# Per-half completion semaphores for the embedding gathers, and the wait that guards reuse of the shared top-MLP PSUM bank

A Trainium2 kernel in raw Bass, reviewed for correctness before it was run.

## The reference

~~~python
import numpy as np
import jax
import jax.numpy as jnp
def _softmax(x, axis=-1):
    return jax.nn.softmax(x, axis=axis)
def _gelu(x):
    return jax.nn.gelu(x, approximate=True)
def _silu(x):
    return jax.nn.silu(x)
def _sigmoid(x):
    return jax.nn.sigmoid(x)
def _layernorm(x, axis=-1, eps=1e-05):
    m = jnp.mean(x, axis=axis, keepdims=True)
    v = jnp.var(x, axis=axis, keepdims=True)
    return (x - m) / jnp.sqrt(v + eps)
def _scatter_add(tgt, idx, src, axis=0):
    return tgt.at[idx].add(src)
def _segment_sum(src, seg, n):
    return jax.ops.segment_sum(src, seg, n)
kernel_name = 'mk_dlrm_tower_d1_rec_r8_a25f33'
def setup_inputs(seed: int=0):
    np.random.seed(seed)
    _w = jnp.asarray
    def _rec_inputs():
        import jax
        import jax.numpy as jnp
        _tk = jax.random.key(seed)
        dense_ctx = jax.random.normal(jax.random.fold_in(_tk, 190), (512, 16), jnp.float32)
        ids = jnp.stack([jax.random.randint(jax.random.fold_in(_tk, 200 + f), (512,), 0, v, jnp.int32) for f, v in enumerate([125000, 125000, 125000, 1250, 1000, 12500, 12500, 12500, 1250, 1250, 1000, 1250, 1250, 1000, 1250, 1250, 1000, 1250, 1250, 1000, 1250, 1250, 1250, 1250, 1250, 12500, 1250, 12500, 12500, 1250, 12500, 1250])], axis=1)
        tbl_0 = 0.05 * jax.random.normal(jax.random.fold_in(_tk, 500 + 0), (125000, 64), jnp.float32)
        tbl_1 = 0.05 * jax.random.normal(jax.random.fold_in(_tk, 500 + 1), (125000, 64), jnp.float32)
        tbl_2 = 0.05 * jax.random.normal(jax.random.fold_in(_tk, 500 + 2), (125000, 64), jnp.float32)
        tbl_3 = 0.05 * jax.random.normal(jax.random.fold_in(_tk, 500 + 3), (1250, 64), jnp.float32)
        tbl_4 = 0.05 * jax.random.normal(jax.random.fold_in(_tk, 500 + 4), (1000, 64), jnp.float32)
        tbl_5 = 0.05 * jax.random.normal(jax.random.fold_in(_tk, 500 + 5), (12500, 64), jnp.float32)
        tbl_6 = 0.05 * jax.random.normal(jax.random.fold_in(_tk, 500 + 6), (12500, 64), jnp.float32)
        tbl_7 = 0.05 * jax.random.normal(jax.random.fold_in(_tk, 500 + 7), (12500, 64), jnp.float32)
        tbl_8 = 0.05 * jax.random.normal(jax.random.fold_in(_tk, 500 + 8), (1250, 64), jnp.float32)
        tbl_9 = 0.05 * jax.random.normal(jax.random.fold_in(_tk, 500 + 9), (1250, 64), jnp.float32)
        tbl_10 = 0.05 * jax.random.normal(jax.random.fold_in(_tk, 500 + 10), (1000, 64), jnp.float32)
        tbl_11 = 0.05 * jax.random.normal(jax.random.fold_in(_tk, 500 + 11), (1250, 64), jnp.float32)
        tbl_12 = 0.05 * jax.random.normal(jax.random.fold_in(_tk, 500 + 12), (1250, 64), jnp.float32)
        tbl_13 = 0.05 * jax.random.normal(jax.random.fold_in(_tk, 500 + 13), (1000, 64), jnp.float32)
        tbl_14 = 0.05 * jax.random.normal(jax.random.fold_in(_tk, 500 + 14), (1250, 64), jnp.float32)
        tbl_15 = 0.05 * jax.random.normal(jax.random.fold_in(_tk, 500 + 15), (1250, 64), jnp.float32)
        tbl_16 = 0.05 * jax.random.normal(jax.random.fold_in(_tk, 500 + 16), (1000, 64), jnp.float32)
        tbl_17 = 0.05 * jax.random.normal(jax.random.fold_in(_tk, 500 + 17), (1250, 64), jnp.float32)
        tbl_18 = 0.05 * jax.random.normal(jax.random.fold_in(_tk, 500 + 18), (1250, 64), jnp.float32)
        tbl_19 = 0.05 * jax.random.normal(jax.random.fold_in(_tk, 500 + 19), (1000, 64), jnp.float32)
        tbl_20 = 0.05 * jax.random.normal(jax.random.fold_in(_tk, 500 + 20), (1250, 64), jnp.float32)
        tbl_21 = 0.05 * jax.random.normal(jax.random.fold_in(_tk, 500 + 21), (1250, 64), jnp.float32)
        tbl_22 = 0.05 * jax.random.normal(jax.random.fold_in(_tk, 500 + 22), (1250, 64), jnp.float32)
        tbl_23 = 0.05 * jax.random.normal(jax.random.fold_in(_tk, 500 + 23), (1250, 64), jnp.float32)
        tbl_24 = 0.05 * jax.random.normal(jax.random.fold_in(_tk, 500 + 24), (1250, 64), jnp.float32)
        tbl_25 = 0.05 * jax.random.normal(jax.random.fold_in(_tk, 500 + 25), (12500, 64), jnp.float32)
        tbl_26 = 0.05 * jax.random.normal(jax.random.fold_in(_tk, 500 + 26), (1250, 64), jnp.float32)
        tbl_27 = 0.05 * jax.random.normal(jax.random.fold_in(_tk, 500 + 27), (12500, 64), jnp.float32)
        tbl_28 = 0.05 * jax.random.normal(jax.random.fold_in(_tk, 500 + 28), (12500, 64), jnp.float32)
        tbl_29 = 0.05 * jax.random.normal(jax.random.fold_in(_tk, 500 + 29), (1250, 64), jnp.float32)
        tbl_30 = 0.05 * jax.random.normal(jax.random.fold_in(_tk, 500 + 30), (12500, 64), jnp.float32)
        tbl_31 = 0.05 * jax.random.normal(jax.random.fold_in(_tk, 500 + 31), (1250, 64), jnp.float32)
        _rk = jax.random.fold_in(_tk, 7)
        W_top1 = 0.0606339 * jax.random.normal(jax.random.fold_in(_tk, 801), (272, 512), jnp.float32)
        W_top2 = 0.0441942 * jax.random.normal(jax.random.fold_in(_tk, 802), (512, 256), jnp.float32)
        W_top3 = 0.0625 * jax.random.normal(jax.random.fold_in(_tk, 803), (256, 1), jnp.float32)
        b_top1 = jnp.zeros((512,), jnp.float32)
        b_top2 = jnp.zeros((256,), jnp.float32)
        return (dense_ctx, ids, tbl_0, tbl_1, tbl_2, tbl_3, tbl_4, tbl_5, tbl_6, tbl_7, tbl_8, tbl_9, tbl_10, tbl_11, tbl_12, tbl_13, tbl_14, tbl_15, tbl_16, tbl_17, tbl_18, tbl_19, tbl_20, tbl_21, tbl_22, tbl_23, tbl_24, tbl_25, tbl_26, tbl_27, tbl_28, tbl_29, tbl_30, tbl_31, W_top1, b_top1, W_top2, b_top2, W_top3)
    dense_ctx, ids, tbl_0, tbl_1, tbl_2, tbl_3, tbl_4, tbl_5, tbl_6, tbl_7, tbl_8, tbl_9, tbl_10, tbl_11, tbl_12, tbl_13, tbl_14, tbl_15, tbl_16, tbl_17, tbl_18, tbl_19, tbl_20, tbl_21, tbl_22, tbl_23, tbl_24, tbl_25, tbl_26, tbl_27, tbl_28, tbl_29, tbl_30, tbl_31, W_top1, b_top1, W_top2, b_top2, W_top3 = _rec_inputs()
    def _L0_rec_setup():
        import jax, jax.numpy as jnp
        import numpy as np
        NUM_COLS = 32
        EMBED_DIM = 64
        LAYER_DIMS = [128, 128]
        BATCH = 1024
        def _cin_layer(X, prev_x, W, b):
            bsz, m, d = X.shape
            h = prev_x.shape[1]
            x_i = jnp.einsum('bmd,bhd->bmhd', X, prev_x).reshape(bsz, m * h, d)
            x_i = jnp.einsum('oc,bcd->bod', W, x_i) + b[None, :, None]
            return x_i
        key = jax.random.key(seed)
        k_x, k_w0, k_w1 = jax.random.split(key, 3)
        X = jax.random.normal(k_x, (BATCH, NUM_COLS, EMBED_DIM), dtype=jnp.float32)
        in0 = NUM_COLS * NUM_COLS
        in1 = NUM_COLS * LAYER_DIMS[0]
        W0 = jax.random.normal(k_w0, (LAYER_DIMS[0], in0), dtype=jnp.float32) * (1.0 / np.sqrt(in0))
        b0 = jnp.zeros((LAYER_DIMS[0],), dtype=jnp.float32)
        W1 = jax.random.normal(k_w1, (LAYER_DIMS[1], in1), dtype=jnp.float32) * (1.0 / np.sqrt(in1))
        b1 = jnp.zeros((LAYER_DIMS[1],), dtype=jnp.float32)
        return {'X': X, 'W0': W0, 'b0': b0, 'W1': W1, 'b1': b1}
    _L0_rec_all = _L0_rec_setup()
    _L0_rec_in = {k: v for k, v in _L0_rec_all.items() if k in ('W0', 'b0', 'W1', 'b1')}
    del _L0_rec_all
    return {'dense_ctx': dense_ctx, 'ids': ids, 'tbl_0': tbl_0, 'tbl_1': tbl_1, 'tbl_2': tbl_2, 'tbl_3': tbl_3, 'tbl_4': tbl_4, 'tbl_5': tbl_5, 'tbl_6': tbl_6, 'tbl_7': tbl_7, 'tbl_8': tbl_8, 'tbl_9': tbl_9, 'tbl_10': tbl_10, 'tbl_11': tbl_11, 'tbl_12': tbl_12, 'tbl_13': tbl_13, 'tbl_14': tbl_14, 'tbl_15': tbl_15, 'tbl_16': tbl_16, 'tbl_17': tbl_17, 'tbl_18': tbl_18, 'tbl_19': tbl_19, 'tbl_20': tbl_20, 'tbl_21': tbl_21, 'tbl_22': tbl_22, 'tbl_23': tbl_23, 'tbl_24': tbl_24, 'tbl_25': tbl_25, 'tbl_26': tbl_26, 'tbl_27': tbl_27, 'tbl_28': tbl_28, 'tbl_29': tbl_29, 'tbl_30': tbl_30, 'tbl_31': tbl_31, 'W_top1': W_top1, 'b_top1': b_top1, 'W_top2': W_top2, 'b_top2': b_top2, 'W_top3': W_top3, 'L0_rec_W0': _L0_rec_in['W0'], 'L0_rec_b0': _L0_rec_in['b0'], 'L0_rec_W1': _L0_rec_in['W1'], 'L0_rec_b1': _L0_rec_in['b1']}
def reference(dense_ctx, ids, tbl_0, tbl_1, tbl_2, tbl_3, tbl_4, tbl_5, tbl_6, tbl_7, tbl_8, tbl_9, tbl_10, tbl_11, tbl_12, tbl_13, tbl_14, tbl_15, tbl_16, tbl_17, tbl_18, tbl_19, tbl_20, tbl_21, tbl_22, tbl_23, tbl_24, tbl_25, tbl_26, tbl_27, tbl_28, tbl_29, tbl_30, tbl_31, W_top1, b_top1, W_top2, b_top2, W_top3, L0_rec_W0, L0_rec_b0, L0_rec_W1, L0_rec_b1):
    import jax
    import jax.numpy as jnp
    def _L0_rec_ref(X, W0, b0, W1, b1):
        import jax, jax.numpy as jnp
        import numpy as np
        NUM_COLS = 32
        EMBED_DIM = 64
        LAYER_DIMS = [128, 128]
        BATCH = 1024
        def _cin_layer(X, prev_x, W, b):
            bsz, m, d = X.shape
            h = prev_x.shape[1]
            x_i = jnp.einsum('bmd,bhd->bmhd', X, prev_x).reshape(bsz, m * h, d)
            x_i = jnp.einsum('oc,bcd->bod', W, x_i) + b[None, :, None]
            return x_i
        prev_x = X
        cin_outs = []
        for W, b in ((W0, b0), (W1, b1)):
            x_i = _cin_layer(X, prev_x, W, b)
            cin_outs.append(x_i.sum(axis=2))
            prev_x = x_i
        return jnp.concatenate(cin_outs, axis=1)
    e = jnp.stack([tbl_0[ids[:, 0]], tbl_1[ids[:, 1]], tbl_2[ids[:, 2]], tbl_3[ids[:, 3]], tbl_4[ids[:, 4]], tbl_5[ids[:, 5]], tbl_6[ids[:, 6]], tbl_7[ids[:, 7]], tbl_8[ids[:, 8]], tbl_9[ids[:, 9]], tbl_10[ids[:, 10]], tbl_11[ids[:, 11]], tbl_12[ids[:, 12]], tbl_13[ids[:, 13]], tbl_14[ids[:, 14]], tbl_15[ids[:, 15]], tbl_16[ids[:, 16]], tbl_17[ids[:, 17]], tbl_18[ids[:, 18]], tbl_19[ids[:, 19]], tbl_20[ids[:, 20]], tbl_21[ids[:, 21]], tbl_22[ids[:, 22]], tbl_23[ids[:, 23]], tbl_24[ids[:, 24]], tbl_25[ids[:, 25]], tbl_26[ids[:, 26]], tbl_27[ids[:, 27]], tbl_28[ids[:, 28]], tbl_29[ids[:, 29]], tbl_30[ids[:, 30]], tbl_31[ids[:, 31]]], axis=1)
    z = _L0_rec_ref(e, L0_rec_W0, L0_rec_b0, L0_rec_W1, L0_rec_b1)
    z = z.reshape(z.shape[0], -1)
    h = jnp.concatenate([z, dense_ctx], axis=1)
    h = jnp.maximum(h @ W_top1 + b_top1, 0.0)
    h = jnp.maximum(h @ W_top2 + b_top2, 0.0)
    y = h @ W_top3
    return y
_drawn_inputs = setup_inputs
def setup_inputs(seed=0):
    import zlib
    import numpy as np
    out = dict(_drawn_inputs(seed))
    spreads = {'b_top1': (0.0, 1.364),
     'b_top2': (0.0, 0.551),
     'L0_rec_b0': (0.0, 0.1),
     'L0_rec_b1': (0.0, 0.1)}
    factors = {'tbl_0': 8.0,
     'tbl_1': 8.0,
     'tbl_2': 8.0,
     'tbl_3': 8.0,
     'tbl_4': 8.0,
     'tbl_5': 8.0,
     'tbl_6': 8.0,
     'tbl_7': 8.0,
     'tbl_8': 8.0,
     'tbl_9': 8.0,
     'tbl_10': 8.0,
     'tbl_11': 8.0,
     'tbl_12': 8.0,
     'tbl_13': 8.0,
     'tbl_14': 8.0,
     'tbl_15': 8.0,
     'tbl_16': 8.0,
     'tbl_17': 8.0,
     'tbl_18': 8.0,
     'tbl_19': 8.0,
     'tbl_20': 8.0,
     'tbl_21': 8.0,
     'tbl_22': 8.0,
     'tbl_23': 8.0,
     'tbl_24': 8.0,
     'tbl_25': 8.0,
     'tbl_26': 8.0,
     'tbl_27': 8.0,
     'tbl_28': 8.0,
     'tbl_29': 8.0,
     'tbl_30': 8.0,
     'tbl_31': 8.0,
     'L0_rec_W0': 8.0,
     'L0_rec_W1': 5.645,
     'dense_ctx': 3.35}
    for name, (base, spread) in spreads.items():
        noise = np.random.default_rng([zlib.crc32(name.encode()), seed]).standard_normal(out[name].shape)
        drawn = base * np.exp(spread * noise) if base else spread * noise
        out[name] = jnp.asarray(drawn.astype(out[name].dtype))
    for name, factor in factors.items():
        out[name] = (out[name] * factor).astype(out[name].dtype)
    return out
~~~

## The kernel before

This version failed with a semaphore race:

~~~text
SemaphoreRace: PE (I-524) waits for semaphore $114 gathered0 >= 64, which can be met by Pool (I-82) (incremented it to 16), Pool (I-85) (incremented it to 32), Pool (I-88) (incremented it to 48), Pool (I-91) (incremented it to 64) and also by Pool (I-94) (incremented it to 80), Pool (I-97) (incremented it to 96), Pool (I-100) (incremented it to 112), Pool (I-103) (incremented it to 128): on hardware the wait may pass after either.
~~~

~~~python
import concourse.bass as bass
from concourse import mybir
from contextlib import ExitStack
import numpy as np
B = 512
M = 32
D = 64
O = 128
HALF = M // 2
SHIFTS = 4
LAST = 4
PAIRS = SHIFTS * HALF + LAST
GRAM = HALF // 2
COLS = PAIRS + GRAM + 1
VCOLS = PAIRS + 1
UNIT = 32
SUB = UNIT // 2
GROUP = 8
UNITS = 4
CHUNK = UNIT * UNITS
CHUNKS = B // CHUNK
ALL = CHUNKS * UNITS
PER_GATHER = 128 // M
TILES = UNIT // PER_GATHER
BLOCKS = [(u, 2) for u in range(0, ALL - 2, 2)] + [(ALL - 2, 1), (ALL - 1, 1)]
TOP1, TOP2 = 512, 256
DENSE = 16
BANK = 512
W1_PARTS = (0, 2, 8, 16, 24, 32)
def build(nc, table, ids, base, w1t, w0p, w0x, w0g, cin_b, top1, top1d, top2, top3, b_top, dense, out):
    F32, I32 = mybir.dt.float32, mybir.dt.int32
    ALU, ACT = mybir.AluOpType, mybir.ActivationFunctionType
    with ExitStack() as ctx:
        def sb(name, cols, dt=F32):
            return ctx.enter_context(nc.sbuf_tensor(name, [128, cols], dt))
        def sem(name):
            return ctx.enter_context(nc.semaphore(name))
        def at(t, col, dims, part=0, parts=128):
            row = t[:, :].ap[0][0]
            return bass.AP(t[:, :].tensor, part * row + col, [[row, parts]] + dims)
        t_sb = sb("t_sb", 2 * COLS * CHUNK)
        coef = sb("coef", VCOLS * O)
        coef_t_at = COLS * CHUNK
        rows = sb("rows", UNITS * TILES * D)
        prod = [sb(f"prod{n}", SUB // 2 * 4 * COLS) for n in range(4)]
        xx = [sb(f"xx{n}", SUB * 2 * M) for n in range(2)]
        w1_sb = sb("w1_sb", M * O)
        w0p_sb = sb("w0p_sb", 4 * VCOLS)
        w0x_sb = sb("w0x_sb", 2 * 2 * HALF * HALF)
        w0g_sb = w0x_sb
        ident = sb("ident", 128)
        stack = [sb(f"stack{n}", UNIT * n) for n in (1, 2)]
        acc_sb = [sb(f"acc_sb{n}", 2 * O) for n in range(2)]
        hid1 = [sb(f"hid1_{n}", TOP1) for n in range(2)]
        hid2 = [sb(f"hid2_{n}", TOP2) for n in range(2)]
        y_sb = sb("y_sb", B)
        cin_bias = sb("cin_bias", 4)
        top_bias = sb("top_bias", 6)
        top3_sb = sb("top3_sb", 2)
        idx = sb("idx", ALL * TILES, I32)
        cross = coef
        pair_in, cross_in, base_in = 0, 2 * 4 * VCOLS, 2 * 4 * VCOLS + 4 * HALF * HALF
        ids_in = base_in + idx.shape[1]
        top1_at, top1d_at = 0, 2 * TOP1
        top2_at = top1d_at + TOP1
        dense_at = top2_at + 4 * TOP2
        z_at = dense_at + B
        psum = ctx.enter_context(nc.psum_tensor("psum", [128, 8 * BANK], F32))
        def bank(n, col=0, cols=BANK, part=0, parts=128):
            return psum[part:part + parts, n * BANK + col:n * BANK + col + cols]
        XT = (0, 6)
        ACC = 1
        TG = 2
        TOP = 7
        ACC_BANK = [ACC] * (len(BLOCKS) - 2) + [TOP, XT[0]]
        Z_BANK = [TOP] * (len(BLOCKS) - 3) + [ACC, XT[1], XT[1]]
        C_BANKS = (TOP, ACC, TG, TG + 1)
        W_BANKS = (TG, TG + 1, TG + 2, TG + 3, ACC, TOP)
        ids_in_sb = sem("ids_in_sb")
        w0p_in_sb, w0x_in_sb = sem("w0p_in_sb"), sem("w0x_in_sb")
        w1_in_sb = [sem(f"w1_in_sb{n}") for n in range(len(W1_PARTS) - 1)]
        small_in_sb = sem("small_in_sb")
        top_in_sb = sem("top_in_sb")
        w0g_in_sb = sem("w0g_in_sb")
        idx_ready = sem("idx_ready")
        ident_zero, ident_ready = sem("ident_zero"), sem("ident_ready")
        gathered = [sem(f"gathered{s}") for s in range(UNITS)]
        xt_done = sem("xt_done")
        xx_ready = sem("xx_ready")
        gram_ready = sem("gram_ready")
        prod_ready = sem("prod_ready")
        fills_ready = sem("fills_ready")
        w0_ready = sem("w0_ready")
        bias_ready = sem("bias_ready")
        t_done = sem("t_done")
        t_copied = [sem(f"t_copied{p}") for p in range(2)]
        block_done = sem("block_done")
        acc_copied = sem("acc_copied")
        z_done, z_copied = sem("z_done"), sem("z_copied")
        stack_ready = sem("stack_ready")
        u_done = sem("u_done")
        u_copied = [sem(f"u_copied{n}") for n in range(2)]
        fold_step = sem("fold_step")
        coef_tr = sem("coef_tr")
        coef_ready = [sem(f"coef_ready{n}") for n in range(2)]
        l1_done, l1_ready = sem("l1_done"), sem("l1_ready")
        l2_done, l2_ready = sem("l2_done"), sem("l2_ready")
        l3_done, l3_ready = sem("l3_done"), sem("l3_ready")
        stored = sem("stored")
        PAIR_BY = [int(x in (1, 4, 7, 10, 17, 20, 23)) for x in range(M)]
        CROSS_BY = [0] * M
        W_BY = PAIR_BY + CROSS_BY
        V_GROUPS = -(-VCOLS // 4)
        COPIER = [0] * 8 + [n % 2 for n in range(8, V_GROUPS)]
        FOLDED = 3
        TOP_DMAS = 5
        def wait(eng, s, n):
            if n > 0:
                eng.wait_ge(s, n)
        block = ctx.enter_context(nc.Block())
        @block.sync
        def _(sp):
            sp.dma_start(at(t_sb, ids_in, [[1, idx.shape[1]]]).bitcast(I32), ids).then_inc(ids_in_sb, 16)
            sp.dma_start(at(t_sb, pair_in, [[1, 2 * 4 * VCOLS]]), w0p).then_inc(w0p_in_sb, 16)
            for n, (x0, x1) in enumerate(zip(W1_PARTS, W1_PARTS[1:])):
                sp.dma_start(w1_sb[:, x0 * O:x1 * O], w1t[:, x0 * O:x1 * O]).then_inc(w1_in_sb[n], 16)
            sp.dma_start(at(t_sb, cross_in, [[1, 4 * HALF * HALF]]), w0x).then_inc(w0x_in_sb, 16)
            sp.dma_start(cin_bias[:, 0:2], cin_b).then_inc(small_in_sb, 16)
            sp.dma_start(top_bias[:, :], b_top).then_inc(small_in_sb, 16)
            sp.wait_ge(u_done, 2 * M)
            sp.dma_start(w0g_sb[:, :], w0g).then_inc(w0g_in_sb, 16)
            sp.dma_start(w1_sb[:, top1_at:top1_at + 2 * TOP1], top1).then_inc(top_in_sb, 16)
            sp.dma_start(w1_sb[:, top2_at:top2_at + 4 * TOP2], top2).then_inc(top_in_sb, 16)
            sp.dma_start(top3_sb[:, :], top3).then_inc(top_in_sb, 16)
            sp.dma_start(w1_sb[:, top1d_at:top1d_at + TOP1], top1d).then_inc(top_in_sb, 16)
            sp.dma_start(w1_sb[:, dense_at:dense_at + B], dense).then_inc(top_in_sb, 16)
            sp.wait_ge(l3_ready, CHUNKS)
            sp.dma_start(out, y_sb[0:1, :]).then_inc(stored, 16)
            sp.wait_ge(stored, 16)
        def t_at(u):
            return u // UNITS % 2 * COLS * CHUNK + u % UNITS * UNIT
        def copier(group, p):
            return int(p == 1 and group % 2 == 1)
        def copied(n, groups):
            return sum(copier(i, p) == n if i // 4 >= UNITS else p == n == 0 for i in range(groups) for p in range(2))
        def transpose_rows(pe, u, g):
            pe.wait_ge(gathered[u % UNITS], 16 * (u // UNITS * TILES + TILES // 2 * (g + 1)))
            for ready in (xx_ready, gram_ready, prod_ready):
                wait(pe, ready, 2 * (u - 1) + g + 1)
            for t in range(TILES // 4):
                c = (u % UNITS * TILES + TILES // 2 * g + 2 * t) * D
                last = pe.matmul(bank(XT[g], 128 * t, 128), rows[:, c:c + 2 * D], ident[:, :],
                                 is_transpose=True, start=True, stop=True)
            last.then_inc(xt_done, 1)
        def narrow_group(pe, u, v):
            g = v // 2
            p, x0 = prod[2 * (u % 2) + g], g * SUB // 2 * 2 * M + HALF
            for n in range(GROUP // 2):
                j = GROUP // 2 * (v % 2) + n
                x = x0 + j * 2 * M
                for k in range(2):
                    for e in range(2):
                        y = (4 * j + 2 * k + e) * COLS
                        for r in range(2):
                            last = pe.matmul(bank(TG + 2 * (v % 2) + r, n * COLS, COLS, 32 * (2 * e + k), M),
                                             xx[u % 2][D * r:D * (r + 1), x:x + M],
                                             p[D * r:D * (r + 1), y:y + COLS], start=True, stop=True)
            return last
        def wide_group(pe, u, v):
            g = v // 2
            p, x0 = prod[2 * (u % 2) + g], g * SUB // 2 * 2 * M + HALF
            for n in range(2):
                for i in range(2):
                    j = 4 * (v % 2) + 2 * i + n
                    x, y = x0 + j * 2 * M, 4 * j * COLS
                    for k in range(2):
                        for r in range(2):
                            last = pe.matmul(bank(TG + 2 * (v % 2) + r, 2 * n * COLS, 2 * COLS, 32 * (2 * i + k), M),
                                             xx[u % 2][D * r:D * (r + 1), x:x + M],
                                             p[D * r:D * (r + 1), y + 2 * k * COLS:y + 2 * (k + 1) * COLS],
                                             start=True, stop=True)
            return last
        def t_group(pe, u, v):
            if v % 2 == 0:
                pe.wait_ge(gram_ready, 2 * u + v // 2 + 1)
                pe.wait_ge(prod_ready, 2 * u + v // 2 + 1)
            for n in range(2):
                wait(pe, t_copied[n], copied(n, 4 * u + v - 1))
            last = (narrow_group if u < UNITS else wide_group)(pe, u, v)
            last.then_inc(t_done, 1)
        def copy_t(eng, copy, n, u, v):
            if u == UNITS and v < 2:
                eng.wait_ge(coef_tr, V_GROUPS)
            if u >= 2 * UNITS:
                eng.wait_ge(block_done, (u - 2 * UNITS) // 2 + 1)
            eng.wait_ge(t_done, 4 * u + v + 1)
            if u < UNITS:
                src = at(psum, (TG + 2 * (v % 2)) * BANK, [[1, COLS], [BANK, 2], [COLS, GROUP // 2]])
                dst = at(t_sb, t_at(u) + v * GROUP // 2, [[CHUNK, COLS], [SUB, 2], [1, GROUP // 2]])
                copy(dst, src).then_inc(t_copied[n], 1)
            for p in range(2 if u >= UNITS else 0):
                if copier(4 * u + v, p) != n:
                    continue
                for e in range(2):
                    src = at(psum, (TG + 2 * (v % 2)) * BANK + e * COLS, [[1, COLS], [BANK, 2], [2 * COLS, 2]], D * p, D)
                    dst = at(t_sb, t_at(u) + v * GROUP + 4 * p, [[CHUNK, COLS], [2, 2], [1, 2]], D * e, D)
                    last = copy(dst, src)
                last.then_inc(t_copied[n], 1)
        def act_copy_t(act, u, v):
            copy_t(act, lambda o, i: act.activation(o, i, ACT.Copy), 0, u, v)
        def dve_copy_t(dve, u, v):
            copy_t(dve, dve.tensor_copy, 1, u, v)
        def act_xx(act, u, g):
            act.wait_ge(xt_done, 2 * u + g + 1)
            wait(act, t_done, 4 * (u - 2) + 2 * (g + 1))
            src = at(psum, XT[g] * BANK, [[HALF, SUB], [0, 2], [1, HALF]])
            dst = at(xx[u % 2], g * SUB // 2 * 2 * M, [[M, SUB], [HALF, 2], [1, HALF]])
            act.activation(dst, src, ACT.Copy).then_inc(xx_ready, 1)
        def act_gram(act, u, g):
            act.wait_ge(xt_done, 2 * u + g + 1)
            wait(act, t_done, 4 * (u - 2) + 2 * (g + 1))
            src = at(psum, XT[g] * BANK, [[HALF, SUB], [GRAM, 2], [1, GRAM]])
            dst = at(prod[2 * (u % 2) + g], PAIRS, [[2 * COLS, SUB], [COLS, 2], [1, GRAM]])
            act.activation(dst, src, ACT.Copy).then_inc(gram_ready, 1)
        def products(dve, u, g):
            p, x, x0 = prod[2 * (u % 2) + g], xx[u % 2], g * SUB // 2 * 2 * M
            dve.wait_ge(xt_done, 2 * u + g + 1)
            dve.wait_ge(xx_ready, 2 * u + g + 1)
            wait(dve, t_done, 4 * (u - 2) + 2 * (g + 1))
            for e in range(2):
                dve.tensor_tensor(at(p, e * COLS, [[2 * COLS, SUB], [HALF, SHIFTS], [1, HALF]]),
                                  at(psum, XT[g] * BANK, [[HALF, SUB], [0, SHIFTS], [1, HALF]]),
                                  at(x, x0 + SHIFTS * e, [[M, SUB], [1, SHIFTS], [1, HALF]]), ALU.mult)
            dve.tensor_tensor(at(p, SHIFTS * HALF, [[2 * COLS, SUB], [COLS, 2], [1, LAST]]),
                              at(psum, XT[g] * BANK, [[HALF, SUB], [LAST, 2], [1, LAST]]),
                              at(x, x0 + HALF // 2, [[M, SUB], [LAST, 2], [1, LAST]]), ALU.mult)\
                .then_inc(prod_ready, 1)
        def w_bank_free(pe, n):
            if n >= len(W_BANKS):
                by = W_BY[n - len(W_BANKS)]
                pe.wait_ge(u_copied[by], W_BY[:n - len(W_BANKS) + 1].count(by))
        def pair_product(pe, x):
            if x in W1_PARTS:
                pe.wait_ge(w1_in_sb[W1_PARTS.index(x)], 16)
            if x == 0:
                pe.wait_ge(w0_ready, 1)
            w_bank_free(pe, x)
            pe.matmul(bank(W_BANKS[x % len(W_BANKS)], 0, 4 * VCOLS), w1_sb[:, x * O:(x + 1) * O], w0p_sb[:, :],
                      start=True, stop=True).then_inc(u_done, 1)
        def cross_product(pe, x):
            if x == 0:
                pe.wait_ge(w0_ready, 2)
            w_bank_free(pe, M + x)
            k, y = divmod(x, HALF)
            c = (2 * k * HALF + y) * HALF
            pe.matmul(bank(W_BANKS[(M + x) % len(W_BANKS)], 0, HALF * HALF), w1_sb[:, x * O:(x + 1) * O],
                      w0x_sb[:, c:c + HALF * HALF], start=True, stop=True).then_inc(u_done, 1)
        def copy_pairs(eng, copy, x):
            eng.wait_ge(u_done, x + 1)
            src = at(psum, W_BANKS[x % len(W_BANKS)] * BANK, [[VCOLS, 4], [1, VCOLS]])
            copy(at(t_sb, coef_t_at + x, [[M, 4], [128, VCOLS]]), src).then_inc(u_copied[PAIR_BY[x]], 1)
        def copy_cross(eng, copy, x):
            eng.wait_ge(u_done, M + x + 1)
            copy(cross[:, x * HALF * HALF:(x + 1) * HALF * HALF],
                 bank(W_BANKS[(M + x) % len(W_BANKS)], 0, HALF * HALF)).then_inc(u_copied[CROSS_BY[x]], 1)
        XS, KS = HALF * HALF, HALF ** 3
        def add_cross(dve, e, i, k, dims, src, src_dims):
            dst = coef_t_at + i * 128 + 2 * M * e + HALF + HALF * k
            return dve.tensor_tensor(at(t_sb, dst, dims), at(t_sb, dst, dims),
                                     at(cross, k * KS + src, src_dims), ALU.add)
        def fold_first(dve, k):
            for e in range(2):
                add_cross(dve, e, 0, k, [[HALF * 128, SHIFTS], [128, HALF], [1, HALF]],
                          SHIFTS * e * HALF, [[HALF, SHIFTS], [XS, HALF], [1, HALF]])
                last = add_cross(dve, e, SHIFTS * HALF, k, [[128, LAST], [1, HALF]],
                                 LAST * e * XS + HALF // 2 * HALF, [[XS, LAST], [1, HALF]])
            last.then_inc(fold_step, 1)
        def fold_second(dve, k, shifts):
            for s in shifts:
                e, i = divmod(s, SHIFTS)
                for h, n in ((0, HALF - s), (HALF - s, s)) if s else ():
                    last = add_cross(dve, e, i * HALF + h, k, [[128, n], [1, HALF]],
                                     (h + s) % HALF * XS + (HALF - s) * HALF, [[XS, n], [1, HALF]])
            for e in range(2 if 0 in shifts else 0):
                last = add_cross(dve, e, SHIFTS * HALF, k, [[128, LAST], [1, HALF]],
                                 (HALF // 2 + LAST * e) * XS + HALF // 2 * HALF, [[XS, LAST], [1, HALF]])
            last.then_inc(fold_step, 1)
        def transpose_coef(pe, n):
            if n < HALF and n % 4 == 0:
                pe.wait_ge(fold_step, FOLDED + 1 + n // 4)
            if n >= 4:
                pe.wait_ge(coef_ready[COPIER[n - 4]], COPIER[:n - 3].count(COPIER[n - 4]))
            for i in range(4 * n, min(4 * n + 4, VCOLS)):
                c = coef_t_at + i * 128
                last = pe.matmul(bank(C_BANKS[n % 4], (i - 4 * n) * 128, 128), t_sb[:, c:c + 128],
                                 ident[:, :], is_transpose=True, start=True, stop=True)
            last.then_inc(coef_tr, 1)
        def copy_coef(eng, copy, n):
            eng.wait_ge(fold_step, 2 if n < HALF // 2 else FOLDED + SHIFTS)
            c = min(4, VCOLS - 4 * n) * O
            eng.wait_ge(coef_tr, n + 1)
            copy(coef[:, 4 * n * O:4 * n * O + c], bank(C_BANKS[n % 4], 0, c)).then_inc(coef_ready[COPIER[n]], 1)
        def contract(pe, b, part):
            u, units = BLOCKS[b]
            if part == 0:
                for n in range(2):
                    wait(pe, t_copied[n], copied(n, 4 * (u + units)))
                if ACC_BANK[b] == ACC:
                    wait(pe, acc_copied, b)
                elif ACC_BANK[b] == TOP:
                    pe.wait_ge(z_copied, b - 1)
                for i in range(GRAM):
                    contract_tile(pe, b, i, GRAM, 0, PAIRS + i, w0g_sb[:, i * O:(i + 1) * O])
            for i in range(VCOLS * part // 4, VCOLS * (part + 1) // 4):
                last = contract_tile(pe, b, i, VCOLS, 1, i if i < PAIRS else COLS - 1, coef[:, i * O:(i + 1) * O])
            if part == 3:
                last.then_inc(block_done, 1)
        def contract_tile(pe, b, i, n, half, col, w):
            u, units = BLOCKS[b]
            width = units * UNIT
            places = 128 // width
            c, j = t_at(u) + col * CHUNK, i % places * width
            return pe.matmul(bank(ACC_BANK[b], half * O, O, j, width), t_sb[:, c:c + width], w,
                             start=i < places, stop=i >= n - places, tile_position=(0, j))
        def copy_acc(dve, b):
            dve.wait_ge(block_done, b + 1)
            wait(dve, z_done, b - 1)
            dve.tensor_copy(acc_sb[b % 2][:, :], bank(ACC_BANK[b], 0, 2 * O)).then_inc(acc_copied, 1)
        def z_out(b, n):
            width = BLOCKS[b][1] * UNIT
            return bank(Z_BANK[b], 2 * O + n * width, width)
        def sum_z(pe, b):
            if b == 0:
                pe.wait_ge(stack_ready, 2)
            pe.wait_ge(acc_copied, b + 1)
            if Z_BANK[b] == TOP:
                wait(pe, l3_ready, (b - 1) // 2 - 1 + 1 if b % 2 == 0 else b // 2)
            if b > 0 and Z_BANK[b - 1] == Z_BANK[b]:
                pe.wait_ge(z_copied, b)
            for n in range(2):
                last = pe.matmul(z_out(b, n), acc_sb[b % 2][:, n * O:(n + 1) * O], stack[BLOCKS[b][1] - 1][:, :],
                                 start=True, stop=True)
            last.then_inc(z_done, 1)
        def copy_z(act, b):
            act.wait_ge(z_done, b + 1)
            u, units = BLOCKS[b]
            for n in range(2):
                last = act.activation(at(w1_sb, z_at + n * B + u * UNIT, [[1, units * UNIT]]), z_out(b, n),
                                      ACT.Identity, bias=cin_bias[:, 2 + n:3 + n])
            last.then_inc(z_copied, 1)
        END = CHUNKS - 1
        L1_LAST = [bank(TG + j, 0, CHUNK) for j in range(TOP1 // 128)]
        L2_LAST = [bank(XT[0], 0, CHUNK), bank(ACC, 0, CHUNK)]
        L3_LAST = bank(TG, 0, CHUNK, 0, 1)
        Z_BLOCKS = [sum(u < UNITS * (c + 1) for u, units in BLOCKS) for c in range(CHUNKS)]
        def l1_out(c, j):
            return L1_LAST[j] if c == END else bank(TOP, j * CHUNK, CHUNK)
        def l2_out(c, j):
            return L2_LAST[j] if c == END else bank(TOP, j * CHUNK, CHUNK)
        def l3_out(c):
            return L3_LAST if c == END else bank(TOP, 2 * CHUNK, CHUNK, 0, 1)
        def l1(pe, c):
            if c == 0:
                pe.wait_ge(top_in_sb, TOP_DMAS * 16)
            def dense_part(j):
                pe.matmul(l1_out(c, j), w1_sb[:, top1d_at + 128 * j:top1d_at + 128 * (j + 1)],
                          w1_sb[:, dense_at + c * CHUNK:dense_at + (c + 1) * CHUNK], start=True, stop=False)
            for j in range(TOP1 // 128 if c == END else 0):
                dense_part(j)
            pe.wait_ge(z_copied, Z_BLOCKS[c])
            for j in range(TOP1 // 128):
                if c < END:
                    dense_part(j)
                for n in range(2):
                    w, z = top1_at + n * TOP1 + 128 * j, z_at + n * B + c * CHUNK
                    last = pe.matmul(l1_out(c, j), w1_sb[:, w:w + 128], w1_sb[:, z:z + CHUNK], start=False, stop=(n == 1))
                if c == END or j == TOP1 // 128 - 1:
                    last.then_inc(l1_done, 1)
        def l1_relu(act, c):
            for j in range(TOP1 // 128):
                act.wait_ge(l1_done, c + 1 + (j if c == END else 0))
                act.activation(hid1[c % 2][:, j * CHUNK:(j + 1) * CHUNK], l1_out(c, j), ACT.Relu,
                               bias=top_bias[:, j:j + 1]).then_inc(l1_ready, 1)
        def l2(pe, c):
            for j in range(TOP2 // 128):
                for n in range(TOP1 // 128):
                    if j == 0 and (c == END or n == 0):
                        pe.wait_ge(l1_ready, TOP1 // 128 * c + (n + 1 if c == END else TOP1 // 128))
                    w = top2_at + n * TOP2 + 128 * j
                    last = pe.matmul(l2_out(c, j), w1_sb[:, w:w + 128], hid1[c % 2][:, n * CHUNK:(n + 1) * CHUNK],
                                     start=(n == 0), stop=(n == 3))
                if c == END or j == TOP2 // 128 - 1:
                    last.then_inc(l2_done, 1)
        def l2_relu(act, c):
            for j in range(TOP2 // 128):
                act.wait_ge(l2_done, c + 1 + (j if c == END else 0))
                act.activation(hid2[c % 2][:, j * CHUNK:(j + 1) * CHUNK], l2_out(c, j), ACT.Relu,
                               bias=top_bias[:, 4 + j:5 + j]).then_inc(l2_ready, 1)
        def l3(pe, c):
            for n in range(TOP2 // 128):
                if c == END or n == 0:
                    pe.wait_ge(l2_ready, TOP2 // 128 * c + (n + 1 if c == END else TOP2 // 128))
                last = pe.matmul(l3_out(c), top3_sb[:, n:n + 1], hid2[c % 2][:, n * CHUNK:(n + 1) * CHUNK],
                                 start=(n == 0), stop=(n == 1))
            last.then_inc(l3_done, 1)
        def copy_y(act, c):
            act.wait_ge(l3_done, c + 1)
            act.activation(y_sb[0:1, c * CHUNK:(c + 1) * CHUNK], l3_out(c), ACT.Copy).then_inc(l3_ready, 1)
        def top_step(u, n):
            c = (u - n) // UNITS
            return c if 0 <= c < END - 1 and u == UNITS * c + n else None
        @block.gpsimd
        def _(pool):
            pool.memset(ident[:, :], 0.0).then_inc(ident_zero, 1)
            pool.wait_ge(ident_zero, 1)
            pool.affine_select(out=ident[:, :], in_=ident[:, :], compare_op=ALU.not_equal, fill=1.0, base=0,
                               pattern=[[-1, 128]], channel_multiplier=1).then_inc(ident_ready, 1)
            pool.wait_ge(idx_ready, 1)
            for u in range(ALL):
                s = u % UNITS
                for n in range(TILES):
                    if u >= UNITS and n % (TILES // 2) == 0:
                        pool.wait_ge(xt_done, 2 * (u - UNITS) + n // (TILES // 2) + 1)
                    c = (s * TILES + n) * D
                    g = u * TILES + n
                    pool.indirect_dma_start(rows[:, c:c + D], None, table[:, :],
                                            bass.IndirectOffsetOnAxis(ap=idx[:, g:g + 1], axis=0))\
                        .then_inc(gathered[s], 16)
        @block.tensor
        def _(pe):
            pe.wait_ge(ident_ready, 1)
            for n in range(10):
                pe.matmul(bank(TG, 0, 128), ident[:, :], ident[:, :], start=True, stop=True)
            for x in range(M):
                pair_product(pe, x)
                if x in (11, 21):
                    transpose_rows(pe, 0, (11, 21).index(x))
            for x in range(M):
                if x in (0, 10):
                    transpose_rows(pe, 1, (0, 10).index(x))
                cross_product(pe, x)
                if x == 22:
                    transpose_rows(pe, 2, 0)
            pe.wait_ge(u_copied[0], W_BY.count(0))
            pe.wait_ge(fills_ready, 1)
            for v in range(4):
                t_group(pe, 0, v)
            for n in range(V_GROUPS):
                if n == C_BANKS.index(TG):
                    pe.wait_ge(t_copied[0], copied(0, 3))
                transpose_coef(pe, n)
                if n == 10:
                    transpose_rows(pe, 2, 1)
            for n in range(2):
                pe.wait_ge(coef_ready[n], COPIER.count(n))
            pe.wait_ge(w0g_in_sb, 16)
            for u in range(1, ALL):
                b = u // 2 - 1
                if u == ALL - 1:
                    contract(pe, b, 2)
                for g in range(2):
                    t_group(pe, u, 2 * g)
                    t_group(pe, u, 2 * g + 1)
                    if 2 < u + 1 < ALL:
                        transpose_rows(pe, u + 1, g)
                    if u < ALL - 1 and b >= 0:
                        contract(pe, b, 2 * (u % 2) + g)
                    if u == ALL - 1 and g == 0:
                        contract(pe, b, 3)
                        contract(pe, b + 1, 0)
                    if g == 0 and top_step(u, 7) is not None:
                        l1(pe, top_step(u, 7))
                    if g == 1 and top_step(u, 7) is not None:
                        l2(pe, top_step(u, 7))
                    if g == 0 and top_step(u, 8) is not None:
                        l3(pe, top_step(u, 8))
                if u % 2 == 0 and b >= 1:
                    sum_z(pe, b - 1)
            for part in range(1, 4):
                contract(pe, len(BLOCKS) - 2, part)
            sum_z(pe, len(BLOCKS) - 3)
            for part in range(4):
                contract(pe, len(BLOCKS) - 1, part)
            sum_z(pe, len(BLOCKS) - 2)
            l1(pe, END - 1)
            sum_z(pe, len(BLOCKS) - 1)
            l2(pe, END - 1)
            l1(pe, END)
            l3(pe, END - 1)
            l2(pe, END)
            l3(pe, END)
        @block.scalar
        def _(act):
            def plain(o, i):
                return act.activation(o, i, ACT.Copy)
            act.dma_start(at(t_sb, base_in, [[1, idx.shape[1]]]).bitcast(I32), base).then_inc(ids_in_sb, 16)
            for x in range(M):
                if x in (14, 24):
                    act_xx(act, 0, (14, 24).index(x))
                    act_gram(act, 0, (14, 24).index(x))
                if PAIR_BY[x] == 0:
                    copy_pairs(act, plain, x)
            for x in range(M):
                if x in (2, 12):
                    act_xx(act, 1, (2, 12).index(x))
                    act_gram(act, 1, (2, 12).index(x))
                copy_cross(act, plain, x)
            for v in range(4):
                act_copy_t(act, 0, v)
            for n in range(V_GROUPS):
                if n == 2:
                    act_xx(act, 2, 0)
                if n == 6:
                    act_gram(act, 2, 0)
                if COPIER[n] == 0:
                    copy_coef(act, plain, n)
                if n == 14:
                    act_xx(act, 2, 1)
            act_gram(act, 2, 1)
            act.wait_ge(bias_ready, 1)
            for u in range(1, ALL):
                for g in range(2):
                    act_copy_t(act, u, 2 * g)
                    act_copy_t(act, u, 2 * g + 1)
                    if 2 < u + 1 < ALL:
                        act_xx(act, u + 1, g)
                        act_gram(act, u + 1, g)
                    if g == 0 and top_step(u, 7) is not None:
                        l1_relu(act, top_step(u, 7))
                    if g == 1 and top_step(u, 7) is not None:
                        l2_relu(act, top_step(u, 7))
                    if g == 0 and top_step(u, 8) is not None:
                        copy_y(act, top_step(u, 8))
                if u % 2 == 0 and u >= 4:
                    copy_z(act, u // 2 - 2)
            copy_z(act, len(BLOCKS) - 3)
            copy_z(act, len(BLOCKS) - 2)
            l1_relu(act, END - 1)
            copy_z(act, len(BLOCKS) - 1)
            l2_relu(act, END - 1)
            l1_relu(act, END)
            copy_y(act, END - 1)
            l2_relu(act, END)
            copy_y(act, END)
        @block.vector
        def _(dve):
            dve.wait_ge(ids_in_sb, 32)
            n = idx.shape[1]
            dve.tensor_tensor(idx[:, :], at(t_sb, ids_in, [[1, n]]).bitcast(I32),
                              at(t_sb, base_in, [[1, n]]).bitcast(I32), ALU.add).then_inc(idx_ready, 1)
            dve.wait_ge(w0p_in_sb, 16)
            n = 4 * VCOLS
            dve.tensor_tensor(w0p_sb[:, :], t_sb[:, pair_in:pair_in + n], t_sb[:, pair_in + n:pair_in + 2 * n],
                              ALU.add).then_inc(w0_ready, 1)
            for n in range(8):
                last = dve.memset(at(prod[n // 2], COLS * (1 + SUB * (n % 2)) - 1, [[COLS, SUB]]), 1.0)
            last.then_inc(fills_ready, 1)
            dve.wait_ge(fills_ready, 1)
            for x in range(M):
                if PAIR_BY[x] == 1:
                    copy_pairs(dve, dve.tensor_copy, x)
                if x == 10:
                    dve.wait_ge(w0x_in_sb, 16)
                    n = HALF * HALF
                    dve.tensor_tensor(at(w0x_sb, 0, [[2 * n, 2], [n, 2], [1, n]]),
                                      at(t_sb, cross_in, [[n, 2], [0, 2], [1, n]]),
                                      at(t_sb, cross_in + 2 * n, [[n, 2], [0, 2], [1, n]]), ALU.add).then_inc(w0_ready, 1)
                    products(dve, 0, 0)
            products(dve, 0, 1)
            dve.wait_ge(ident_ready, 1)
            dve.tensor_tensor(stack[1][:, :], ident[:, 0:2 * UNIT], ident[:, 2 * UNIT:4 * UNIT], ALU.add)\
                .then_inc(stack_ready, 1)
            products(dve, 1, 0)
            dve.wait_ge(stack_ready, 1)
            dve.tensor_tensor(stack[0][:, :], stack[1][:, 0:UNIT], stack[1][:, UNIT:2 * UNIT], ALU.add)\
                .then_inc(stack_ready, 1)
            dve.wait_ge(small_in_sb, 32)
            dve.tensor_scalar(cin_bias[:, 2:4], cin_bias[:, 0:2], float(D), None, ALU.mult).then_inc(bias_ready, 1)
            products(dve, 1, 1)
            for n in range(2):
                dve.wait_ge(u_copied[n], W_BY[:M + HALF].count(n))
            fold_first(dve, 0)
            dve.wait_ge(fold_step, 1)
            fold_second(dve, 0, range(2 * SHIFTS))
            for n in range(2):
                dve.wait_ge(u_copied[n], W_BY.count(n))
            fold_first(dve, 1)
            dve.wait_ge(fold_step, FOLDED)
            for i in range(SHIFTS):
                fold_second(dve, 1, (i, SHIFTS + i))
            for n in range(V_GROUPS):
                if COPIER[n] == 1:
                    copy_coef(dve, dve.tensor_copy, n)
            for g in range(2):
                products(dve, 2, g)
            for u in range(1, ALL):
                if u % 2 == 0 and u >= 4:
                    copy_acc(dve, u // 2 - 2)
                for g in range(2):
                    if u >= UNITS:
                        dve_copy_t(dve, u, 2 * g + 1)
                    if 2 < u + 1 < ALL:
                        products(dve, u + 1, g)
            for b in range(len(BLOCKS) - 3, len(BLOCKS)):
                copy_acc(dve, b)
def _pairs():
    out = np.zeros((2, 2, PAIRS, 2), np.int64)
    for e in range(2):
        for k in range(2):
            at = [(h, (h + s) % HALF) for s in range(SHIFTS * e, SHIFTS * (e + 1)) for h in range(HALF)]
            at += [(h, h + HALF // 2) for h in range(LAST * e, LAST * (e + 1))]
            out[e, k] = np.array(at) + HALF * k
    return out.reshape(4, PAIRS, 2)
def kernel(**inputs):
    import concourse.bacc as bacc
    from concourse import mybir as _mybir
    from concourse.bass_utils import run_bass_kernel_spmd
    a = {name: np.asarray(x) for name, x in inputs.items()}
    tables = [a[f"tbl_{f}"] for f in range(M)]
    starts = np.cumsum([0] + [t.shape[0] for t in tables])[:-1].astype(np.int32)
    ids = np.concatenate([
        a["ids"][:CHUNK].reshape(UNITS, 2, TILES // 2, PER_GATHER, M).transpose(3, 4, 0, 2, 1).reshape(128, -1),
        a["ids"][CHUNK:].reshape(-1, TILES // 2, 2, 2, 2, M).transpose(2, 4, 5, 0, 1, 3).reshape(128, -1)], axis=1)
    base = np.ascontiguousarray(np.broadcast_to(np.tile(starts, PER_GATHER)[:, None], ids.shape))
    w0 = a["L0_rec_W0"].reshape(O, M, M)
    w1 = a["L0_rec_W1"].reshape(O, M, O)
    pairs = _pairs()
    w0p = np.zeros((O, 2, 4, VCOLS), w0.dtype)
    w0p[:, 0, :, :PAIRS] = w0[:, pairs[..., 0], pairs[..., 1]]
    other = pairs[..., 0] != pairs[..., 1]
    w0p[:, 1, :, :PAIRS][:, other] = w0[:, pairs[..., 1], pairs[..., 0]][:, other]
    w0p[:, 0, 0, PAIRS] = a["L0_rec_b0"]
    lo, hi = slice(0, HALF), slice(HALF, M)
    w0x = np.stack([w0[:, lo, hi], w0[:, hi, lo], w0[:, hi, lo].transpose(0, 2, 1), w0[:, lo, hi].transpose(0, 2, 1)], axis=1)
    w0g = w0.reshape(O, M, 2, 2, GRAM).transpose(3, 2, 1, 4, 0).reshape(128, GRAM * O)
    arrays = {
        "table": np.concatenate(tables, axis=0),
        "ids": ids,
        "base": base,
        "w1t": w1.transpose(2, 1, 0).reshape(O, M * O),
        "w0p": w0p.reshape(O, -1),
        "w0x": w0x.reshape(O, -1),
        "w0g": w0g,
        "cin_b": np.stack([a["L0_rec_b0"], a["L0_rec_b1"]], axis=1),
        "top1": a["W_top1"][:2 * O].reshape(2, O, TOP1).transpose(1, 0, 2).reshape(O, -1),
        "top1d": np.pad(a["W_top1"][2 * O:], ((0, 128 - DENSE), (0, 0))),
        "top2": a["W_top2"].reshape(4, 128, TOP2).transpose(1, 0, 2).reshape(128, -1),
        "top3": a["W_top3"].reshape(2, 128).T,
        "b_top": np.concatenate([a["b_top1"].reshape(4, 128), a["b_top2"].reshape(2, 128)], axis=0).T,
        "dense": np.pad(a["dense_ctx"].T, ((0, 128 - DENSE), (0, 0))),
    }
    arrays = {name: np.ascontiguousarray(x) for name, x in arrays.items()}
    nc = bacc.Bacc("TRN2", target_bir_lowering=False, num_devices=1)
    args = [nc.dram_tensor(name, x.shape, _mybir.dt.from_np(x.dtype), kind="ExternalInput").ap()
            for name, x in arrays.items()]
    out = nc.dram_tensor("out", (4, B // 4), _mybir.dt.float32, kind="ExternalOutput").ap()
    build(nc, *args, out)
    r = run_bass_kernel_spmd(nc, [arrays], core_ids=[0])
    return r.results[0]["out"].reshape(B, 1)
~~~

## The change

The kernel gathers embedding rows unit by unit and transposes each unit in two halves. The change gives each half of each row slot its own completion semaphore, so the first-half transpose can start as soon as its own four gathers have landed. It also makes the partial-sum step wait for `b // 2` finished top-MLP chunks before it writes the bank that the MLP output shares.

~~~diff
--- before.py
+++ after.py
@@ -83,9 +83,9 @@
         top_in_sb = sem("top_in_sb")
         w0g_in_sb = sem("w0g_in_sb")
         idx_ready = sem("idx_ready")
         ident_zero, ident_ready = sem("ident_zero"), sem("ident_ready")
-        gathered = [sem(f"gathered{s}") for s in range(UNITS)]
+        gathered = [[sem(f"gathered{s}_{g}") for g in range(2)] for s in range(UNITS)]
         xt_done = sem("xt_done")
         xx_ready = sem("xx_ready")
         gram_ready = sem("gram_ready")
         prod_ready = sem("prod_ready")
@@ -143,9 +143,9 @@
             return int(p == 1 and group % 2 == 1)
         def copied(n, groups):
             return sum(copier(i, p) == n if i // 4 >= UNITS else p == n == 0 for i in range(groups) for p in range(2))
         def transpose_rows(pe, u, g):
-            pe.wait_ge(gathered[u % UNITS], 16 * (u // UNITS * TILES + TILES // 2 * (g + 1)))
+            pe.wait_ge(gathered[u % UNITS][g], 16 * TILES // 2 * (u // UNITS + 1))
             for ready in (xx_ready, gram_ready, prod_ready):
                 wait(pe, ready, 2 * (u - 1) + g + 1)
             for t in range(TILES // 4):
                 c = (u % UNITS * TILES + TILES // 2 * g + 2 * t) * D
@@ -333,9 +333,9 @@
             if b == 0:
                 pe.wait_ge(stack_ready, 2)
             pe.wait_ge(acc_copied, b + 1)
             if Z_BANK[b] == TOP:
-                wait(pe, l3_ready, (b - 1) // 2 - 1 + 1 if b % 2 == 0 else b // 2)
+                wait(pe, l3_ready, b // 2)
             if b > 0 and Z_BANK[b - 1] == Z_BANK[b]:
                 pe.wait_ge(z_copied, b)
             for n in range(2):
                 last = pe.matmul(z_out(b, n), acc_sb[b % 2][:, n * O:(n + 1) * O], stack[BLOCKS[b][1] - 1][:, :],
@@ -424,9 +424,9 @@
                     c = (s * TILES + n) * D
                     g = u * TILES + n
                     pool.indirect_dma_start(rows[:, c:c + D], None, table[:, :],
                                             bass.IndirectOffsetOnAxis(ap=idx[:, g:g + 1], axis=0))\
-                        .then_inc(gathered[s], 16)
+                        .then_inc(gathered[s][n // (TILES // 2)], 16)
         @block.tensor
         def _(pe):
             pe.wait_ge(ident_ready, 1)
             for n in range(10):
~~~

## The check

The check is the build for the chip, then a run in the instruction-level simulator with its race detector on. The run must end, and the outputs must be finite and agree with the reference within bounds. The ways it can end:

A. it passes
B. a data race: two accesses to the same memory (SBUF, PSUM or DRAM) that nothing orders, a PSUM bank conflict among them
C. a semaphore race: a wait that different increments can meet, or an increment or clear that is not ordered with a wait and can change what the wait sees
D. deadlock or hang: instructions wait on each other for ever, whether the build finds the cycle, the simulator stops, or the run times out
E. NaN or inf turns up in an output or on the way
F. wrong values: finite, but they differ from the reference by more than the check allows
G. a read of memory that was never written or still holds another tile's data, or an access out of bounds
H. the build refuses the kernel: no space, an operand or instruction that the hardware rules do not allow, or a check of the builder such as low-precision accumulation
I. the chip stops the program with an error

## The review, before the run

**Gather counts.** `TILES` is 8, so `n // (TILES // 2)` sends tiles 0–3 to half 0 and tiles 4–7 to half 1. Each half collects 4 × 16 = 64 per trip. The wait is `16 * TILES // 2 * (u // UNITS + 1)`, which is 64, 128, 192, 256, so every wait needs all the increments issued so far. `transpose_rows` reads tiles `4g + 2t` and `4g + 2t + 1`, which are exactly the tiles of half `g`.

**Can a later trip meet an earlier wait?** Pool issues half `g` of unit `u` only after `xt_done >= 2 * (u - UNITS) + g + 1`. PE raises that count after it has passed the earlier wait and read the rows. This orders both the semaphore and the reuse of `rows`.

**Other semaphores.**
- `ids_in_sb` (32), `small_in_sb` (32) and `top_in_sb` (80) are waited at their full totals.
- `t_copied`, `u_copied` and `coef_ready` are split by copying engine. The remaining engine semaphores each have one incrementing engine.

**TOP bank.** `sum_z` writes columns 256–383, which `l3_out` also uses.
- `l3(0)` runs at u=8 and `sum_z(2)` at the end of u=8; the wait is now 1, where it was 0.
- `l3(1)` and `sum_z(4)` meet at u=12; the wait is now 2, where it was 1.
- Blocks 0, 1, 3 and 5 wait for 0, 0, 1 and 2, as before.
- ACT issues `copy_y` in g=0 of the same unit, before anything that depends on that `sum_z`, so the stronger wait cannot deadlock.
- `l1(0)` and `l1(1)` wait for `z_copied` 2 and 4. `l2` waits for all four ReLUs and `l3` for both.

**Tail banks.**
- `contract(7, 0)` takes TOP after `z_copied >= 6`.
- `contract(8, 0)` takes bank 0 without a wait of its own, but `t_group(15, ...)` has already waited for `gram_ready` and `prod_ready` up to 32.
- `sum_z(6)` writes ACC after `acc_copied >= 7`, and `l1(2)` reuses TOP after `acc_copied >= 8` in `sum_z(7)`.
- The last layer 1 uses banks 2–5 after all 64 T groups are copied. The last layer 2 uses banks 0 and 1 after `acc_copied >= 9` and `z_copied >= 9`.
- `l1_done` reaches 3, then 4 + j, as `l1_relu` expects.

**SBUF reuse.**
- The input staging in `t_sb` is overwritten by `copy_t(0, v)`, which lies behind `t_done`, then `prod_ready`, then DVE's earlier reads.
- The coefficient half is protected by `eng.wait_ge(coef_tr, V_GROUPS)`. From unit 8 on, `block_done` guards each region (block 0 for units 8–9, block 3 for units 14–15).
- `cross` aliases `coef`; its rewrite waits for `fold_step` 2 or 7.
- `w0g` and the top weights land after `u_done` 64.
- `xx` and `prod` wait for the T groups of unit `u - 2`. `acc_sb` waits for `z_done >= b - 1`.

**Progress.** The interleavings at pair products 11 and 21, cross products 0, 10 and 22, and coefficient group 10 were followed across PE, ACT and DVE. Each wait is met by work earlier in the other engines' streams.

**Layout, numerics, space.**
- Both id permutations match the lanes written by the narrow and wide copies.
- The fold indices match `_pairs`, and the all-ones column carries `b0`.
- Row indices stay far below 2^24, and the integer add of them is exact.
- Accumulation groups sharing a bank × quadrant run one after another, so a later start flag destroys no open sum.
- Every PSUM column read has been written. SBUF use is about 199 KiB per partition, and four more semaphores fit.

**Least trusted place.** `act_gram` and `products` of the same unit half both read bank `XT[g]`, and nothing orders the two reads. Overlapping reads by ScalarE and VectorE of one bank × quadrant are a collision on silicon by the Trainium skill (PSUM — Partial Sum Buffer). They are reads only, so no byte is contested, and a detector that needs a write in the pair will not report them. The ACT and DVE halves of `copy_t` also share banks, but they use partitions 0–63 and 64–127.

A 0.77, B 0.11, C 0.04, D 0.03, E 0.005, F 0.025, G 0.01, H 0.005, I 0.005

Forecast: A

## The result

The version failed with a data race.

~~~text
PsumBankConflict: PSUM bank conflict (core 0): DVE READ(psum) and the earlier Activation READ(psum) both use PSUM bank 0, partitions 0-31, and nothing orders them: the earlier instruction is Activation instruction #13 and engine DVE is only synchronized with Activation instructions through #12. Two engines may not access one 2048-byte PSUM bank within the same 32-partition quadrant at the same time, reads included and whether or not their bytes overlap (here partitions 0-127 on Activation and 0-127 on DVE): the bank is one single-ported RAM per partition and the hardware does not arbitrate. On trn2 the NEFF runs to completion and NRT reports TRAINIUM_NC_ERROR_TYPE_PSUM_COLLISION (NRT_EXEC_COMPLETED_WITH_ERR, code 1004), a colliding read can return corrupted data and a colliding Activation or DVE write is mostly dropped; measured for every pairing of a PE write, an Activation read or write and a DVE read or write in one block, clean across quadrants and across banks. Order the two with a semaphore wait, or put them on different banks. (neuron-cc's scheduler fences such pairs, in a pass concourse does not run; Tile serializes the accesses to each PSUM bank.)
Prior Instruction I-3245 : ACT Activation wait:S[xt_done]>=1 out=[dt.float32@prod0_set+68:[[2464, 128], [77, 32], [1, 8]]] in=[dt.float32@psum_set:[[4096, 128], [1, 256]], 0, 1, 0] func=ActivationFunctionType.Copy  update:S[gram_ready]++1
Current Instruction I-3928 : DVE TensorTensor wait:S[xx_ready]>=1 out=[dt.float32@prod0_set:[[2464, 128], [154, 16], [1, 64]]] in=[dt.float32@psum_set:[[4096, 128], [16, 16], [0, 4], [1, 16]], dt.float32@xx0_set:[[1024, 128], [32, 16], [1, 4], [1, 16]]] op=AluOpType.mult 
~~~

## The repair

A later version passed the same check. Against the failing version:

~~~diff
--- before.py
+++ after.py
@@ -145,7 +145,7 @@
             return sum(copier(i, p) == n if i // 4 >= UNITS else p == n == 0 for i in range(groups) for p in range(2))
         def transpose_rows(pe, u, g):
             pe.wait_ge(gathered[u % UNITS][g], 16 * TILES // 2 * (u // UNITS + 1))
-            for ready in (xx_ready, gram_ready, prod_ready):
+            for ready in (xx_ready, prod_ready):
                 wait(pe, ready, 2 * (u - 1) + g + 1)
             for t in range(TILES // 4):
                 c = (u % UNITS * TILES + TILES // 2 * g + 2 * t) * D
@@ -217,9 +217,9 @@
             dst = at(xx[u % 2], g * SUB // 2 * 2 * M, [[M, SUB], [HALF, 2], [1, HALF]])
             act.activation(dst, src, ACT.Copy).then_inc(xx_ready, 1)
         def act_gram(act, u, g):
-            act.wait_ge(xt_done, 2 * u + g + 1)
+            act.wait_ge(xx_ready, 2 * u + g + 1)
             wait(act, t_done, 4 * (u - 2) + 2 * (g + 1))
-            src = at(psum, XT[g] * BANK, [[HALF, SUB], [GRAM, 2], [1, GRAM]])
+            src = at(xx[u % 2], g * SUB // 2 * 2 * M, [[M, SUB], [GRAM, 2], [1, GRAM]])
             dst = at(prod[2 * (u % 2) + g], PAIRS, [[2 * COLS, SUB], [COLS, 2], [1, GRAM]])
             act.activation(dst, src, ACT.Copy).then_inc(gram_ready, 1)
         def products(dve, u, g):
~~~

## Which parts matter

Each of these was run through the same check:

- only the part of the repair at lines 148 to 148 (from `for ready in (xx_ready, gram_ready, prod_ready):`) of the failing version: failed with a data race, as before
- only the part of the repair at lines 220 to 222 (from `act.wait_ge(xt_done, 2 * u + g + 1)`) of the failing version: passed the check

## Why

**The fault.** Two engines read the same PSUM bank and no semaphore orders them. `act_gram` waits with `act.wait_ge(xt_done, 2 * u + g + 1)` and reads `src = at(psum, XT[g] * BANK, [[HALF, SUB], [GRAM, 2], [1, GRAM]])`. `products` waits with `dve.wait_ge(xt_done, 2 * u + g + 1)` and `dve.wait_ge(xx_ready, 2 * u + g + 1)`. It then reads `at(psum, XT[g] * BANK, [[HALF, SUB], [0, SHIFTS], [1, HALF]])`. Both reads cover all 128 partitions of bank `XT[g]`.

On ACT, `act_xx` comes first and `act_gram` second. `xx_ready` is raised when `act_xx` completes, so DVE can be released with the gram copy still to run. DVE waits for `gram_ready` nowhere, and ACT does not wait for `prod_ready` before this read.

**How the message arises.** The DVE instruction waits for `S[xx_ready]>=1`, so 2u + g + 1 = 1. That is `products(dve, 0, 0)`, with its first output at the start of `prod0`. The ACT instruction waits for `S[xt_done]>=1` and writes `prod0` at column 68, which is `PAIRS`, so it is `act_gram(act, 0, 0)`.

The ACT stream before it holds one `dma_start` and ten `copy_pairs` (x = 0, 2, 3, 5, 6, 8, 9, 11, 12, 13). Counting from 1, with each wait attached to its instruction, `act_xx` is #12 and `act_gram` is #13. This agrees with the message: DVE is synchronised through #12 and the conflict is with #13. `XT[0]` is 0, hence "PSUM bank 0". The same pair of waits serves every unit and half, so the two functions themselves order the pair on no trip. By reading, one trip (unit 2, half 0) is ordered indirectly through `coef_ready` and `coef_tr`; the tool reports only the first unordered pair.

**Relation to the change.** The change touches neither `act_gram` nor `products`. The earlier version stopped at a wait of 64 on `gathered0`, which is `transpose_rows(pe, 0, 0)`. That transpose raises the `xt_done` which both readers need. The unordered pair was therefore already in the code, behind the first report. No run shows what the earlier version would have reported next.

**The repair.** Lines 220 to 222 alone passed the check, so they are the cure. `act_gram` now waits for `xx_ready` and copies from `xx[u % 2]`. `act_xx` stores each 16-column group twice in 32 columns. The new pattern `[[M, SUB], [GRAM, 2], [1, GRAM]]` reads the first copy of each, so the values are the same. ACT no longer reads the bank beside DVE, and the conflict is removed rather than hidden. The `xx_ready` wait also orders the read behind ACT's own write. Reuse of `xx` remains guarded: `act_xx` two units later waits for `t_done`, and `t_group` waits for `gram_ready`.

Line 148 alone failed as before. Dropping `gram_ready` from `transpose_rows` only removes a wait on PE that has nothing to guard once the gram copy leaves PSUM; it does not touch the order between `act_gram` and `products`. By reading, other waits order the rewrites of the bank behind the gram copy even without lines 220 to 222: up to unit 2 the `u_copied` waits of the product loops, from unit 3 on the `gram_ready` wait in `t_group`.

Making `products` wait for `gram_ready` should also order the pair, at the cost of delaying DVE (not run).

**Not settled.** The run shows that nothing orders the reads. It does not show how often they would overlap in time.

## On a chip

Harm is possible whenever the two reads overlap. The Trainium skill (PSUM — Partial Sum Buffer) reports that a ScalarE read against a VectorE read in one bank and quadrant raised the collision error on every measured execute, with the two streams made to overlap, and that colliding readers mostly get wrong data. The tool message lists the same pairing as measured and says that a colliding read can return corrupted data. How often this kernel's reads would coincide on a chip is not shown.

## The review in hindsight

The review found the exact pair, stated that nothing orders it, and cited the rule that such reads collide, yet forecast A. The step that went wrong is: "They are reads only, so no byte is contested, and a detector that needs a write in the pair will not report them."

That the detector needs a write was assumed, and nothing in the code or the check says so. The check's list puts "a PSUM bank conflict among them" under data races. The cited rule counts reads against reads, because the contested thing is the bank and not a byte. The review kept the suspicion open and gave B only 0.11.

The code was enough to settle it. `products` waits for `xx_ready`, which `act_xx`, ahead of `act_gram` on ACT, raises, and `gram_ready` is not waited for on DVE at all.

The review's clearance of the gather semaphores and of the `l3_ready` wait is consistent with the runs: the repaired version keeps both and passes.

## What to carry to other kernels

In PSUM, check ordering for each bank and 32-partition quadrant between every two engines, two readers included. A read-only pair is not safe just because no byte is written. When one engine issues two reads of a bank and signals after the first, the engine it releases can meet the second. A consumer that can take its data from an SBUF copy its own engine already makes removes the pair without a new wait across engines, though it must still wait for that copy to complete. When a fix clears one race report, search the code behind that point for faults the first report kept from being reached.
